# A change to a kernel

A Trainium2 kernel in Tile for eight cores. Each change is traced through the code before it is run; then its result is given, and at the end why.

## The inputs

From the reference program:

~~~python
kernel_name = 'mk_prb_d1_jaxref_r4_f24f47'
~~~

The reference program's inputs, by name, type and shape, before any split over the cores:

~~~text
L0_attn_x: bfloat16 [16, 1024, 256]
L0_attn_w_qkv: bfloat16 [768, 256]
L0_attn_b_qkv: bfloat16 [768]
L0_attn_w_out: bfloat16 [256, 256]
L0_attn_b_out: bfloat16 [256]
L0_ffn_base_w: bfloat16 [256, 256]
L0_ffn_base_b: bfloat16 [256]
L0_ffn_lora_A: bfloat16 [256, 8]
L0_ffn_lora_B: bfloat16 [8, 8, 256]
L0_ffn_router_w: bfloat16 [8, 256]
L0_ffn_router_b: bfloat16 [8]
~~~

## The kernel

This version passes the check below. Lines that stand in the diff are not repeated here, as marked.

~~~python
from collections import deque
import ml_dtypes
import numpy as np
import concourse.bass as bass
from concourse import mybir
F32 = mybir.dt.float32
BF = mybir.dt.bfloat16
AF = mybir.ActivationFunctionType
ALU = mybir.AluOpType
AX = mybir.AxisListType
PSUM = bass.MemoryType.PSUM
T, D, H, DH = 1024, 256, 16, 16
NBLK = T // 128
SWAP32 = [i ^ 1 for i in range(32)]
def input_shard_spec():
    return {"L0_attn_x": (("core_a", "core_b", "hbm"), None, None)}
def _rope_tables():
    inv = (1.0 / 10000.0 ** (np.arange(0, DH, 2, dtype=np.float32) / np.float32(DH))).astype(np.float32)
    ang = np.arange(T, dtype=np.float32)[None, :] * inv[:, None]
    cos, sin = np.cos(ang), np.sin(ang)
    ct = np.zeros((128, T), np.float32)
    st = np.zeros((128, T), np.float32)
    for p in range(128):
        i = (p % DH) // 2
        ct[p] = cos[i]
        st[p] = -sin[i] if p % 2 == 0 else sin[i]
    return ct.astype(ml_dtypes.bfloat16), st.astype(ml_dtypes.bfloat16)
def head_of(g, i):
    t, v = g // 2, g % 2
    return 8 * t + 2 * i + v
class K:
    pass
def kernel(tc, ins, outs):
    nc = tc.nc
    out = outs[0]
    x = ins["L0_attn_x"]
    ct_np, st_np = _rope_tables()
    ct_d = nc.inline_tensor(ct_np, name="rope_cos")
    st_d = nc.inline_tensor(st_np, name="rope_sin")
    id_d = nc.inline_tensor(np.eye(128, dtype=np.float32).astype(ml_dtypes.bfloat16), name="ident")
    msk = np.zeros((128, 2), np.float32)
    for p in range(128):
        msk[p, (p // DH) % 2] = 1.0
    mk_d = nc.inline_tensor(msk, name="headmask")
    ET = mybir.EngineType
# ... lines 46 to 52 stand in the diff
        tc.tile_pool(name="psM", bufs=1, space=PSUM) as psM,
        nc.allow_low_precision(reason="bf16 activations"),
        tc.manual_schedule(engines={ET.PE, ET.Activation, ET.DVE, ET.Pool, ET.SP}),
    ):
        xs = cp.tile([128, 16, D], BF, name="xs")
        xv = x.rearrange("b (k p) f -> p (b k) f", p=128)
        wq_raw = cp.tile([128, 6, D], BF, name="wq_raw")
        wqv = ins["L0_attn_w_qkv"].rearrange("(t p) d -> p t d", p=128)
        ident = cp.tile([128, 128], BF, name="ident")
        ct = cp.tile([128, T], BF, name="ct")
        st = cp.tile([128, T], BF, name="st")
        hm = cp.tile([128, 2], F32, name="hm")
        bqk_b = cp.tile([128, 4], BF, name="bqk_b")
        bv = cp.tile([128, D], BF, name="bv")
        br = cp.tile([128, 8], BF, name="br")
        wo_raw = cp.tile([128, 2, D], BF, name="wo_raw")
        bw_raw = cp.tile([128, 2, D], BF, name="bw_raw")
        AR = cp.tile([128, 2, 16], BF, name="AR")
# ... lines 71 to 86 stand in the diff
        nc.sync.dma_start(out=wo_raw[:], in_=ins["L0_attn_w_out"].rearrange("(t p) d -> p t d", p=128))
        nc.sync.dma_start(out=bw_raw[:], in_=ins["L0_ffn_base_w"].rearrange("(t p) d -> p t d", p=128))
        nc.sync.dma_start(out=rw_raw[:], in_=ins["L0_ffn_router_w"][:, :])
        nc.sync.dma_start(out=AR[:, :, 0:8], in_=ins["L0_ffn_lora_A"].rearrange("(k p) r -> p k r", p=128))
        nc.sync.dma_start(out=Bm_raw[:], in_=ins["L0_ffn_lora_B"].rearrange("e r d -> (e r) d"))
        nc.sync.dma_start(out=br[:], in_=ins["L0_ffn_router_b"][:].partition_broadcast(128))
        nc.sync.dma_start(out=bo2[:, 0, :], in_=ins["L0_attn_b_out"][:].unsqueeze(0))
        nc.sync.dma_start(out=bo2[:, 1, :], in_=ins["L0_ffn_base_b"][:].unsqueeze(0))
        eps = 1e-5
        half = cp.tile([128, 4], F32, name="half")
        nc.gpsimd.memset(half[:], -0.5)
        B = []
        for b in range(2):
            k = K()
            k.xnT = cp.tile([128, 2, T], BF, name=f"xnT{b}")
            k.mv = cp.tile([128, 8, 2], F32, name=f"mv{b}")
            k.rstd = cp.tile([128, 8], F32, name=f"rstd{b}")
            k.KT = [cp.tile([128, T], BF, name=f"KT{b}{t}") for t in range(2)]
# ... lines 105 to 111 stand in the diff
        every = cp.tile([128, 8, 16, D], BF, name="every")
        WT = cp.tile([128, 2, 768], BF, name="WT")
        WTs = cp.tile([128, 2, 512], BF, name="WTs")
        bqk = cp.tile([128, 4], F32, name="bqk")
        bqks = cp.tile([128, 4], F32, name="bqks")
        baseT = cp.tile([128, 2, D], BF, name="baseT")
        Wo = cp.tile([128, 4, D], BF, name="Wo")
        Bm = cp.tile([65, D], BF, name="Bm")
        wpad = cp.tile([128, 2, 4, 4, 32], BF, name="wpad")
        def ln_stats(b, js):
            k = B[b]
            for j in js:
# ... lines 124 to 161 stand in the diff
            for kt in range(2):
# ... lines 163 to 199 stand in the diff
                        lhsT=k.xnT[:, kt, 128 * j : 128 * j + 128],
                        rhs=WT[:, kt, 512:768],
                        start=kt == 0,
# ... lines 203 to 214 stand in the diff
                t, v = g // 2, g % 2
                src = wo_raw[:].rearrange("p n (t i v d) -> p n t i v d", t=2, i=4, v=2)[:, :, t, :, v, :]
                nc.gpsimd.tensor_copy(wpad[:, :, g, :, 0:16], src)
            bps = psM.tile([128, 2, 512], BF, name="M")
            for kt in range(2):
                for n in range(2):
                    nc.tensor.transpose(
                        bps[:, kt, 128 * n : 128 * n + 128], bw_raw[:, n, 128 * kt : 128 * kt + 128], ident[:]
                    )
                nc.tensor.transpose(
                    bps[:, kt, 256:264], rw_raw[:, 128 * kt : 128 * kt + 128], ident[0:8, 0:8]
                )
            nc.vector.tensor_copy(baseT[:], bps[:, :, 0:256])
            nc.vector.tensor_copy(AR[:, :, 8:16], bps[:, :, 256:264])
            yield 800
            ops = psM.tile([128, 4, D], BF, name="M")
            for g in range(4):
                for n in range(2):
                    nc.tensor.transpose(
                        ops[:, g, 128 * n : 128 * n + 128],
                        wpad[:, n, g, :, :].rearrange("p i d -> p (i d)"),
                        ident[:],
                    )
            nc.vector.tensor_copy(Wo[:], ops[:])
            yield 1100
            nc.vector.tensor_scalar(Bm[0:64, :], Bm_raw[:], 2.0, None, ALU.mult)
            nc.vector.tensor_tensor(Bm[64:65, :], bo2[:, 0, :], bo2[:, 1, :], ALU.add)
            yield 400
        def ffn(b):
            k = B[b]
            ps = psM.tile([128, 8, 16], F32, name="M")
            for j in range(8):
                for kt in range(2):
                    nc.tensor.matmul(
                        ps[:, j, :],
                        lhsT=k.xnT[:, kt, 128 * j : 128 * j + 128],
                        rhs=AR[:, kt, :],
                        start=kt == 0,
                        stop=kt == 1,
                    )
            lg = wp.tile([128, 8, 8], F32, name="lg")
            mid = wp.tile([128, 8, 8], F32, name="mid")
            nc.vector.tensor_tensor(
                lg[:], ps[:, :, 8:16], br[:].unsqueeze(1).broadcast_to([128, 8, 8]), ALU.add
            )
            nc.vector.tensor_copy(mid[:], ps[:, :, 0:8])
            mx = wp.tile([128, 8], F32, name="mx")
            nc.vector.tensor_reduce(mx[:], lg[:], AX.X, ALU.max)
            nc.vector.tensor_tensor(lg[:], lg[:], mx[:].unsqueeze(2).broadcast_to([128, 8, 8]), ALU.subtract)
            yield 800
            ge = wp.tile([128, 8, 8], F32, name="ge")
            nc.scalar.activation(ge[:], lg[:], AF.Exp)
            yield 0
            yield 1700
            sm = wp.tile([128, 8], F32, name="sm")
            nc.vector.tensor_reduce(sm[:], ge[:], AX.X, ALU.add)
            nc.vector.reciprocal(sm[:], sm[:])
            gb = wp.tile([128, 8, 8], BF, name="gb")
            nc.vector.tensor_tensor(gb[:], ge[:], sm[:].unsqueeze(2).broadcast_to([128, 8, 8]), ALU.mult)
            z = wp.tile([128, 8, 64], BF, name="z")
            nc.vector.tensor_tensor(
                z[:].rearrange("p j (e r) -> p j e r", e=8),
                gb[:].unsqueeze(3).broadcast_to([128, 8, 8, 8]),
                mid[:].unsqueeze(2).broadcast_to([128, 8, 8, 8]),
                ALU.mult,
            )
            yield 1200
            zp = psM.tile([64, 1024], BF, name="M")
            for j in range(8):
# ... lines 284 to 324 stand in the diff
                every[:, :, lo : lo + n, :],
                mine[:, lo : lo + n, :],
                remote_sem=cc.sems[si],
                repeat="R p b f -> S p R b f",
            )
            cc.wait_inc(cc.sems[si], inc, acquire=[every[:, :, lo : lo + n, :]])
        def store(lo, n, engs):
# ... lines 332 to 354 stand in the diff
                qs = max(q0, 128 * j)
                pcs.append((j, qs - q0, q0 + w - qs))
            res = []
            rest = pcs[:]
            while rest:
                first = rest.pop(0)
                cur, tot = [first], first[2]
                for p in rest[:]:
                    if tot + p[2] <= 512:
                        cur.append(p)
                        tot += p[2]
                        rest.remove(p)
                co, lst = 0, []
                for (j, qo, ww) in cur:
                    lst.append((j, qo, co, ww))
                    co += ww
                res.append(lst)
            return res
        pend = deque()
# ... lines 374 to 380 stand in the diff
            rc = wp.tile([128, 16], F32, name="rc")
            nc.vector.reciprocal(rc[:, 0:nb], t1[:, 0:nb, 16])
            o = On[g % 2]
            nc.vector.tensor_tensor(
                o[:, 0:nb, 0:16],
                t1[:, 0:nb, 0:16],
# ... lines 387 to 397 stand in the diff
            for ui, pieces in enumerate(spec):
                W = sum(p[3] for p in pieces)
                Ps = []
                for pr in range(2):
                    heads = (2 * pr, 2 * pr + 1)
                    s = psS.tile([128, 2, 512], F32, name="S")
                    for (j, qo, co, ww) in pieces:
                        for hi, i in enumerate(heads):
                            nc.tensor.matmul(
                                s[:, hi, co : co + ww],
                                lhsT=k.KT[t][32 * i : 32 * i + 32, 128 * j : 128 * j + 128],
                                rhs=k.Q[t][v][32 * i : 32 * i + 32, q0 + qo : q0 + qo + ww],
                                start=True,
                                stop=True,
                                tile_position=(32 * i, 0),
                            )
                    P = ppool.tile([128, 2, 512], BF, name="P")
                    nc.scalar.activation(P[:, :, 0:W], s[:, :, 0:W], AF.Exp, scale=0.25)
                    for (j, qo, co, ww) in pieces:
                        if 128 * j >= q0:
                            nc.gpsimd.affine_select(
                                P[:, :, co : co + 128],
                                P[:, :, co : co + 128],
                                pattern=[[0, 2], [1, 128]],
                                compare_op=ALU.is_ge,
                                fill=0.0,
                                base=0,
                                channel_multiplier=-1,
                            )
                    Ps.append(P)
                def pv(ui=ui, pieces=pieces, Ps=Ps):
                    if ui == 0:
                        accbox.append(psA.tile([128, 512], F32, name="A"))
                    acc = accbox[0]
                    for pi, (j, qo, co, ww) in enumerate(pieces):
                        for i in range(4):
                            h = head_of(g, i)
                            nc.tensor.matmul(
                                acc[32 * i : 32 * i + 32, qo : qo + ww],
                                lhsT=k.V[:, j, h, :],
                                rhs=Ps[i // 2][:, i % 2, co : co + ww],
                                start=ui == 0 and pi == 0,
                                stop=ui == nun - 1 and pi == len(pieces) - 1,
                                tile_position=(0, 32 * i),
# ... lines 442 to 467 stand in the diff
            nc.scalar.copy(two(WT), two(wps))
            sv = two(wps).rearrange("p k s (a two) -> p k s a two", two=2)
            dv = two(WTs).rearrange("p k s (a two) -> p k s a two", two=2)
# ... lines 471 to 578 stand in the diff
~~~

## The check

Each version is built for the chip and then run in the instruction-level simulator with its race detector on. The run must end, and the outputs must be finite and agree with the reference within bounds. A version can fail by a data race, a semaphore race, a deadlock, NaN or inf, wrong values, a read of memory that it has not written, or a refusal by the build. The simulator fills memory that was never written with NaN and refuses most reads of bytes that still belong to an earlier tile. Tile gives a tile its slot at its first write; tiles of one tag take their slots in the order in which the code first writes them, while other ready work may be reordered; a deadlock over slots is found when the kernel is built. The race detector takes semaphore waits and drains, with what follows from them, as order. Queue order serves between TensorE's matmuls and transposes, except in the row-tile case below; on another engine it does not order a compute instruction's write after an earlier compute instruction's read, whatever the distance. It also counts as data races, when nothing orders them, two engines on one PSUM bank and 32-partition quadrant, reads included; two matmuls from different row tiles of one tiling mode into one bank and quadrant; and two Pool instructions in which different Q7 cores both read or both write the same 16 partitions, the cores being counted from each operand's start partition. A wait on an engine's compute instruction covers its earlier compute instructions. Most reads of SBUF or PSUM bytes last written under another tensor's name are refused, padding included.

## Change 1, to the kernel above

~~~diff
--- before.py
+++ after.py
@@ -46,7 +46,7 @@
     with (
         tc.tile_pool(name="const", bufs=1) as cp,
         tc.tile_pool(name="work", bufs=2) as wp,
-        tc.tile_pool(name="prp", bufs=5) as prp,
+        tc.tile_pool(name="prp", bufs=3) as prp,
         tc.tile_pool(name="pp", bufs=7) as ppool,
         tc.tile_pool(name="psS", bufs=3, space=PSUM) as psS,
         tc.tile_pool(name="psA", bufs=1, space=PSUM) as psA,
@@ -71,16 +71,21 @@
         rw_raw = cp.tile([8, D], BF, name="rw_raw")
         Bm_raw = cp.tile([64, D], BF, name="Bm_raw")
         bo2 = cp.tile([1, 2, D], BF, name="bo2")
-        nc.sync.dma_start(out=xs[:, 0:4, :], in_=xv[:, 0:4, :])
-        nc.scalar.dma_start(out=wq_raw[:], in_=wqv)
-        nc.sync.dma_start(out=ident[:], in_=id_d[:, :])
+        nc.gpsimd.memset(ident[:], 1.0)
+        nc.gpsimd.affine_select(
+            ident[:], ident[:], pattern=[[1, 128]], compare_op=ALU.is_equal, fill=0.0, base=0, channel_multiplier=-1
+        )
+        nc.sync.dma_start(out=xs[:, 0:2, :], in_=xv[:, 0:2, :])
+        nc.scalar.dma_start(out=wq_raw[:, 0:4, :], in_=wqv[:, 0:4, :])
+        nc.sync.dma_start(out=ct[:], in_=ct_d[:, :])
         with nc.allow_non_contiguous_dma(reason="tiny bias"):
             nc.scalar.dma_start(
                 out=bqk_b[:], in_=ins["L0_attn_b_qkv"][0:512].rearrange("(t p) -> p t", p=128)
             )
-        nc.sync.dma_start(out=ct[:], in_=ct_d[:, :])
+        nc.sync.dma_start(out=st[:], in_=st_d[:, :])
         nc.scalar.dma_start(out=hm[:], in_=mk_d[:, :])
-        nc.sync.dma_start(out=st[:], in_=st_d[:, :])
+        nc.sync.dma_start(out=xs[:, 2:4, :], in_=xv[:, 2:4, :])
+        nc.sync.dma_start(out=wq_raw[:, 4:6, :], in_=wqv[:, 4:6, :])
         nc.sync.dma_start(out=bv[:], in_=ins["L0_attn_b_qkv"][512:768].partition_broadcast(128))
         for c in range(1, 4):
             nc.sync.dma_start(out=xs[:, 4 * c : 4 * c + 4, :], in_=xv[:, 4 * c : 4 * c + 4, :])
@@ -105,7 +110,7 @@
             k.Q = [[cp.tile([128, T], BF, name=f"Q{b}{t}{v}") for v in range(2)] for t in range(2)]
             k.V = cp.tile([128, 8, H, 32], BF, name=f"V{b}")
             k.zT = cp.tile([65, T], BF, name=f"zT{b}")
-            k.pre = [None] * 4
+            k.pre = [None] * 2
             B.append(k)
         On = [cp.tile([128, 16, 32], BF, name=f"On{i}") for i in range(2)]
         mine = cp.tile([128, 16, D], BF, name="mine")
@@ -124,38 +129,40 @@
                 stt = wp.tile([128, 6], F32, name="bn")
                 nc.vector.bn_stats(stt[:], xs[:, 8 * b + j, :])
                 nc.vector.bn_aggr(k.mv[:, j, :], stt[:])
-        def ln_rstd(b, c):
+        def ln_rstd(b, j0, n):
             k = B[b]
             vs = wp.tile([128, 4], F32, name="vs")
-            nc.gpsimd.tensor_scalar(vs[:], k.mv[:, 4 * c : 4 * c + 4, 1], eps, None, ALU.add)
-            nc.gpsimd.tensor_tensor(k.rstd[:, 4 * c : 4 * c + 4], vs[:], half[:], ALU.pow)
+            nc.gpsimd.tensor_scalar(vs[:, 0:n], k.mv[:, j0 : j0 + n, 1], eps, None, ALU.add)
+            nc.gpsimd.tensor_tensor(k.rstd[:, j0 : j0 + n], vs[:, 0:n], half[:, 0:n], ALU.pow)
         def ln_apply(b, j, o):
             k = B[b]
             nc.vector.tensor_scalar(
                 o, xs[:, 8 * b + j, :], k.mv[:, j, 0:1], k.rstd[:, j : j + 1], ALU.subtract, ALU.mult
             )
-        def xn_transpose(ps, xn, js):
-            for j in js:
-                for kt in range(2):
-                    nc.tensor.transpose(
-                        ps[:, kt, 128 * j : 128 * j + 128], xn[:, j, 128 * kt : 128 * kt + 128], ident[:]
-                    )
-        def ln_chunk(b, c):
+        def ln_seg(b, j0, n):
             k = B[b]
             xn = wp.tile([128, 4, D], BF, name="xn")
-            ln_stats(b, range(4 * c, 4 * c + 2))
-            yield 800
-            ln_stats(b, range(4 * c + 2, 4 * c + 4))
-            ln_rstd(b, c)
-            yield 800
-            for j in range(4):
-                ln_apply(b, 4 * c + j, xn[:, j, :])
-            yield 800
-            ps = psM.tile([128, 2, 512], BF, name="M")
-            xn_transpose(ps, xn, range(4))
-            nc.vector.tensor_copy(k.xnT[:, :, 512 * c : 512 * c + 512], ps[:])
-            yield 1100
-        def qk_mm(b, c, t, isk, swapped, p):
+            ln_stats(b, range(j0, j0 + n // 2))
+            yield 200 * n
+            ln_stats(b, range(j0 + n // 2, j0 + n))
+            ln_rstd(b, j0, n)
+            yield 200 * n
+            for j in range(n):
+                ln_apply(b, j0 + j, xn[:, j, :])
+            yield 260 * n
+            for j1 in range(0, n, 2):
+                ps = psM.tile([128, 2, 512], BF, name="M")
+                for j in range(2):
+                    for kt in range(2):
+                        nc.tensor.transpose(
+                            ps[:, kt, 128 * j : 128 * j + 128],
+                            xn[:, j1 + j, 128 * kt : 128 * kt + 128],
+                            ident[:],
+                        )
+                a = 128 * (j0 + j1)
+                nc.vector.tensor_copy(k.xnT[:, :, a : a + 256], ps[:, :, 0:256])
+                yield 600
+        def qk_mm(b, j0, n, t, isk, swapped, p):
             k = B[b]
             col = 128 * t + (256 if isk else 0)
             w = WTs if swapped else WT
@@ -163,37 +170,40 @@
                 nc.tensor.matmul(
                     p,
                     lhsT=w[:, kt, col : col + 128],
-                    rhs=k.xnT[:, kt, 512 * c : 512 * c + 512],
+                    rhs=k.xnT[:, kt, 128 * j0 : 128 * (j0 + n)],
                     start=kt == 0,
                     stop=kt == 1,
                 )
-        def qk_chunk(b, c, t, isk):
+        def qk_seg(b, j0, n, t, isk):
             k = B[b]
             bi = (2 if isk else 0) + t
-            sl = slice(512 * c, 512 * c + 512)
+            sl = slice(128 * j0, 128 * (j0 + n))
+            w = 128 * n
             p1 = psM.tile([128, 512], F32, name="M")
-            qk_mm(b, c, t, isk, False, p1[:])
+            qk_mm(b, j0, n, t, isk, False, p1[:, 0:w])
             t1 = wp.tile([128, 512], BF, name="t1")
-            nc.vector.scalar_tensor_tensor(t1[:], p1[:], bqk[:, bi : bi + 1], ct[:, sl], ALU.add, ALU.mult)
-            yield 680
+            nc.vector.scalar_tensor_tensor(
+                t1[:, 0:w], p1[:, 0:w], bqk[:, bi : bi + 1], ct[:, sl], ALU.add, ALU.mult
+            )
+            yield 200 * n
             p2 = psM.tile([128, 512], F32, name="M")
-            qk_mm(b, c, t, isk, True, p2[:])
+            qk_mm(b, j0, n, t, isk, True, p2[:, 0:w])
             t2 = wp.tile([128, 512], BF, name="t2")
-            nc.vector.scalar_tensor_tensor(t2[:], p2[:], bqks[:, bi : bi + 1], st[:, sl], ALU.add, ALU.mult)
+            nc.vector.scalar_tensor_tensor(
+                t2[:, 0:w], p2[:, 0:w], bqks[:, bi : bi + 1], st[:, sl], ALU.add, ALU.mult
+            )
             if isk:
-                nc.vector.tensor_tensor(k.KT[t][:, sl], t1[:], t2[:], ALU.add)
-                yield 1000
+                nc.vector.tensor_tensor(k.KT[t][:, sl], t1[:, 0:w], t2[:, 0:w], ALU.add)
             else:
-                nc.vector.tensor_tensor(t1[:], t1[:], t2[:], ALU.add)
-                yield 1000
+                nc.vector.tensor_tensor(t1[:, 0:w], t1[:, 0:w], t2[:, 0:w], ALU.add)
                 for v in range(2):
-                    nc.vector.tensor_scalar(k.Q[t][v][:, sl], t1[:], hm[:, v : v + 1], None, ALU.mult)
-                yield 540
-        def v_pair(b, j2):
+                    nc.gpsimd.tensor_scalar(k.Q[t][v][:, sl], t1[:, 0:w], hm[:, v : v + 1], None, ALU.mult)
+            yield 260 * n
+        def v_pair(b, j0):
             k = B[b]
             ps = psM.tile([128, 2, D], F32, name="M")
             for jj in range(2):
-                j = 2 * j2 + jj
+                j = j0 + jj
                 for kt in range(2):
                     nc.tensor.matmul(
                         ps[:, jj, :],
@@ -203,12 +213,12 @@
                         stop=kt == 1,
                     )
             nc.vector.tensor_tensor(
-                k.V[:, 2 * j2 : 2 * j2 + 2, :, 0:16],
+                k.V[:, j0 : j0 + 2, :, 0:16],
                 ps[:].rearrange("p j (h d) -> p j h d", h=H),
                 bv[:].rearrange("p (h d) -> p h d", h=H).unsqueeze(1).broadcast_to([128, 2, H, DH]),
                 ALU.add,
             )
-            yield 620
+            yield 750
         def prep_rest():
             nc.gpsimd.memset(wpad[:], 0.0)
             for g in range(4):
@@ -284,41 +294,32 @@
                 nc.tensor.transpose(zp[:, 128 * j : 128 * j + 128], z[:, j, :], ident[:])
             nc.vector.tensor_copy(k.zT[0:64, :], zp[:])
             yield 1100
-            for j2 in range(4):
-                ps = psM.tile([128, 2, D], F32, name="M")
-                for jj in range(2):
-                    j = 2 * j2 + jj
-                    tk = slice(128 * j, 128 * j + 128)
-                    for kt in range(2):
-                        nc.tensor.matmul(
-                            ps[:, jj, :], lhsT=k.xnT[:, kt, tk], rhs=baseT[:, kt, :], start=kt == 0, stop=False
-                        )
-                    nc.tensor.matmul(ps[:, jj, :], lhsT=k.zT[:, tk], rhs=Bm[:], start=False, stop=True)
-                k.pre[j2] = prp.tile([128, 2, D], F32, name="pre")
-                nc.vector.tensor_tensor(
-                    k.pre[j2][:], ps[:], xs[:, 8 * b + 2 * j2 : 8 * b + 2 * j2 + 2, :], ALU.add
+            for j in range(8):
+                ps = psM.tile([128, D], F32, name="M")
+                tk = slice(128 * j, 128 * j + 128)
+                for kt in range(2):
+                    nc.tensor.matmul(
+                        ps[:], lhsT=k.xnT[:, kt, tk], rhs=baseT[:, kt, :], start=kt == 0, stop=False
+                    )
+                nc.tensor.matmul(ps[:], lhsT=k.zT[:, tk], rhs=Bm[:], start=False, stop=True)
+                if j % 4 == 0:
+                    k.pre[j // 4] = prp.tile([128, 4, D], F32, name="pre")
+                nc.vector.tensor_tensor(k.pre[j // 4][:, j % 4, :], ps[:], xs[:, 8 * b + j, :], ALU.add)
+                yield 600
+        def oproj(b, OT, j):
+            k = B[b]
+            ps = psM.tile([128, D], F32, name="M")
+            off = 128 * (j % 4)
+            for g in range(4):
+                nc.tensor.matmul(
+                    ps[:],
+                    lhsT=OT[g][:, off : off + 128],
+                    rhs=Wo[:, g, :],
+                    start=g == 0,
+                    stop=g == 3,
                 )
-                yield 640
-        def oproj(b, q0, OT, j0, n):
-            k = B[b]
-            ps = psM.tile([128, 2, D], F32, name="M")
-            for jj in range(n):
-                off = 128 * (j0 + jj) - q0
-                for g in range(4):
-                    nc.tensor.matmul(
-                        ps[:, jj, :],
-                        lhsT=OT[g][:, off : off + 128],
-                        rhs=Wo[:, g, :],
-                        start=g == 0,
-                        stop=g == 3,
-                    )
-            for jj in range(n):
-                pass
-            o = j0 % 2
-            nc.vector.tensor_tensor(
-                mine[:, 8 * b + j0 : 8 * b + j0 + n, :], ps[:, 0:n, :], k.pre[j0 // 2][:, o : o + n, :], ALU.add
-            )
-            yield 640
+            nc.vector.tensor_tensor(mine[:, 8 * b + j, :], ps[:], k.pre[j // 4][:, j % 4, :], ALU.add)
+            yield 700
         ov = out.rearrange("(r b) (k p) f -> p r (b k) f", b=2, p=128)
         def send(cc, si, lo, n):
             inc = cc.remote_dma_broadcast_einops(
@@ -332,23 +333,49 @@
             for r in range(8):
                 engs[r % len(engs)].dma_start(out=ov[:, r, lo : lo + n, :], in_=every[:, r, lo : lo + n, :])
         misc = deque()
+        done = set()
         budget = [0.0]
+        def add(key, cost, gen):
+            misc.append([key, cost, gen])
+        def step():
+            try:
+                return next(misc[0][2])
+            except StopIteration:
+                done.add(misc.popleft()[0])
+                return 0
         def pump(amount):
-            budget[0] = min(budget[0] + amount, 2500.0)
+            budget[0] = min(budget[0] + amount, 1500.0)
             while misc and budget[0] > 0:
-                try:
-                    budget[0] -= next(misc[0])
-                except StopIteration:
-                    misc.popleft()
-        def pump_all():
-            while misc:
-                try:
-                    next(misc[0])
-                except StopIteration:
-                    misc.popleft()
+                budget[0] -= step()
+        def need(keys):
+            while misc and any(m[0] in keys for m in misc):
+                step()
         def drain(gen):
             for _ in gen:
                 pass
+        def load():
+            return sum(m[1] for m in misc)
+        SEGS = [[(0, 2), (2, 2), (4, 4)], [(0, 4), (4, 4)]]
+        def add_seg(b, j0, n, what):
+            for it in what:
+                if it == "ln":
+                    add(("ln", b, j0), 660 * n + 300 * n, ln_seg(b, j0, n))
+                elif it[0] == "v":
+                    for jj in range(0, n, 2):
+                        add(("v", b, j0), 750, v_pair(b, j0 + jj))
+                else:
+                    t = int(it[1])
+                    add((it[0], b, j0, t), 460 * n, qk_seg(b, j0, n, t, it[0] == "k"))
+        def keys_s(b, q0, w, t):
+            r = []
+            for j0, n in SEGS[b]:
+                if 128 * j0 < q0 + w:
+                    r.append(("k", b, j0, t))
+                    if 128 * (j0 + n) > q0:
+                        r.append(("q", b, j0, t))
+            return r
+        def keys_v(b, jmax):
+            return [("v", b, j0) for j0, n in SEGS[b] if j0 <= jmax]
         def units(q0, w):
             pcs = []
             for j in range((q0 + w) // 128):
@@ -374,7 +401,7 @@
         def flush_pv(n):
             while len(pend) > n:
                 pend.popleft()()
-        def normalize(acc, w, OT, g):
+        def normalize(acc, q0, w, OT, g):
             nb = w // 32
             t1 = wp.tile([128, 16, 32], F32, name="nt")
             nc.vector.transpose(t1[:, 0:nb, :].rearrange("p a b -> p (a b)"), acc[:, 0:w])
@@ -387,11 +414,14 @@
                 rc[:, 0:nb].unsqueeze(2).broadcast_to([128, nb, 16]),
                 ALU.mult,
             )
-            OT[g] = wp.tile([128, 512], BF, name=f"OT{g}")
-            nc.vector.transpose(OT[g][:, 0:w], o[:, 0:nb, :].rearrange("p a b -> p (a b)"))
-        def group(b, q0, w, g, rate, OT, after=None):
+            if g not in OT:
+                OT[g] = wp.tile([128, 512], BF, name=f"OT{g}")
+            lo = q0 % 512
+            nc.vector.transpose(OT[g][:, lo : lo + w], o[:, 0:nb, :].rearrange("p a b -> p (a b)"))
+        def group(b, q0, w, g, rate, OT):
             k = B[b]
             t, v = g // 2, g % 2
+            need(keys_s(b, q0, w, t))
             spec = units(q0, w)
             accbox = []
             nun = len(spec)
@@ -442,26 +472,31 @@
                                 skip_group_check=True,
                             )
                     if ui == nun - 1:
-                        normalize(acc, w, OT, g)
-                        if after is not None:
-                            after(g)
+                        normalize(acc, q0, w, OT, g)
+                pv.norm = ui == nun - 1
+                pv.v = keys_v(b, max(p[0] for p in pieces))
                 pend.append(pv)
                 r = rate * W / 512.0
-                pump(r / 2)
+                if len(pend) > 2:
+                    need(pend[0].v)
+                    if not pend[0].norm:
+                        pump(r / 2)
+                        r = r / 2
                 flush_pv(2)
-                pump(r / 2)
+                pump(r)
         k0 = B[0]
-        ln_stats(0, range(4))
-        ln_rstd(0, 0)
+        ln_stats(0, range(2))
+        ln_rstd(0, 0, 2)
         xn = wp.tile([128, 4, D], BF, name="xn")
-        for j in range(4):
+        for j in range(2):
             ln_apply(0, j, xn[:, j, :])
         wps = psS.tile([128, 2, 1024], BF, name="S")
-        for t in (0, 2, 1, 3, 4, 5):
-            for kt in range(2):
-                nc.tensor.transpose(
-                    wps[:, kt, 128 * t : 128 * t + 128], wq_raw[:, t, 128 * kt : 128 * kt + 128], ident[:]
-                )
+        def wt_transpose(ts):
+            for t in ts:
+                for kt in range(2):
+                    nc.tensor.transpose(
+                        wps[:, kt, 128 * t : 128 * t + 128], wq_raw[:, t, 128 * kt : 128 * kt + 128], ident[:]
+                    )
         def wt_evac(t):
             def two(ap):
                 return ap[:, :, 0:512].rearrange("p k (s c) -> p k s c", s=2)[:, :, :, 128 * t : 128 * t + 128]
@@ -471,108 +506,116 @@
             for kt in range(2):
                 nc.scalar.copy(dv[:, kt, :, :, 0], sv[:, kt, :, :, 1])
                 nc.scalar.copy(dv[:, kt, :, :, 1], sv[:, kt, :, :, 0])
+        wt_transpose((0, 2, 1, 3))
         wt_evac(0)
         nc.gpsimd.tensor_copy(bqk[:], bqk_b[:])
         nc.vector.stream_shuffle(bqks[:], bqk[:], SWAP32)
-        nc.gpsimd.memset(k0.V[:, 0:4, :, 16:32], 1.0)
+        nc.gpsimd.memset(k0.V[:, 0:2, :, 16:32], 1.0)
+        xp = [psM.tile([128, 512], BF, name="M"), psA.tile([128, 512], BF, name="A")]
+        for j in range(2):
+            for kt in range(2):
+                nc.tensor.transpose(
+                    xp[kt][:, 128 * j : 128 * j + 128], xn[:, j, 128 * kt : 128 * kt + 128], ident[:]
+                )
+        nc.vector.tensor_copy(k0.xnT[:, 0, 0:256], xp[0][:, 0:256])
+        nc.scalar.copy(k0.xnT[:, 1, 0:256], xp[1][:, 0:256])
+        s1 = psS.tile([128, 2, 512], F32, name="S")
+        s2 = psS.tile([128, 2, 512], F32, name="S")
+        a1 = psA.tile([128, 512], F32, name="A")
+        a2 = psM.tile([128, 512], F32, name="M")
+        pq = (s1[:, 0, 0:256], s2[:, 0, 0:256])
+        pk = (a1[:, 0:256], a2[:, 0:256])
+        for isk, (p1, p2) in ((False, pq), (True, pk)):
+            qk_mm(0, 0, 2, 0, isk, False, p1)
+            qk_mm(0, 0, 2, 0, isk, True, p2)
+        for isk, (p1, p2) in ((False, pq), (True, pk)):
+            bi = 2 if isk else 0
+            t1 = wp.tile([128, 512], BF, name="t1")
+            t2 = wp.tile([128, 512], BF, name="t2")
+            nc.vector.scalar_tensor_tensor(
+                t1[:, 0:256], p1, bqk[:, bi : bi + 1], ct[:, 0:256], ALU.add, ALU.mult
+            )
+            nc.scalar.activation(t2[:, 0:256], p2, AF.Identity, bias=bqks[:, bi : bi + 1])
+            nc.vector.tensor_tensor(t2[:, 0:256], t2[:, 0:256], st[:, 0:256], ALU.mult)
+            if isk:
+                nc.vector.tensor_tensor(k0.KT[0][:, 0:256], t1[:, 0:256], t2[:, 0:256], ALU.add)
+            else:
+                nc.vector.tensor_tensor(t1[:, 0:256], t1[:, 0:256], t2[:, 0:256], ALU.add)
+                for v in range(2):
+                    nc.gpsimd.tensor_scalar(
+                        k0.Q[0][v][:, 0:256], t1[:, 0:256], hm[:, v : v + 1], None, ALU.mult
+                    )
+        wt_evac(1)
+        wt_transpose((4, 5))
+        nc.scalar.copy(WT[:, :, 512:768], wps[:, :, 512:768])
         for o in On:
             nc.gpsimd.memset(o[:], 0.0)
-        xps = psM.tile([128, 2, 512], BF, name="M")
-        xn_transpose(xps, xn, range(4))
-        nc.vector.tensor_copy(k0.xnT[:, 0, 0:512], xps[:, 0, :])
-        nc.scalar.copy(k0.xnT[:, 1, 0:512], xps[:, 1, :])
-        def qk_fast(t):
-            sq = psS.tile([128, 2, 512], F32, name="S")
-            sk = psS.tile([128, 2, 512], F32, name="S")
-            for isk, s in ((False, sq), (True, sk)):
-                bi = (2 if isk else 0) + t
-                qk_mm(0, 0, t, isk, False, s[:, 0, :])
-                qk_mm(0, 0, t, isk, True, s[:, 1, :])
-                t1 = wp.tile([128, 512], BF, name="t1")
-                t2 = wp.tile([128, 512], BF, name="t2")
-                nc.vector.scalar_tensor_tensor(
-                    t1[:], s[:, 0, :], bqk[:, bi : bi + 1], ct[:, 0:512], ALU.add, ALU.mult
-                )
-                nc.scalar.activation(t2[:], s[:, 1, :], AF.Identity, bias=bqks[:, bi : bi + 1])
-                nc.vector.tensor_tensor(t2[:], t2[:], st[:, 0:512], ALU.mult)
-                if isk:
-                    nc.vector.tensor_tensor(k0.KT[t][:, 0:512], t1[:], t2[:], ALU.add)
-                else:
-                    nc.vector.tensor_tensor(t1[:], t1[:], t2[:], ALU.add)
-                    nc.scalar.activation(k0.Q[t][0][:, 0:512], t1[:], AF.Copy, scale=hm[:, 0:1])
-                    nc.vector.tensor_scalar(k0.Q[t][1][:, 0:512], t1[:], hm[:, 1:2], None, ALU.mult)
-        qk_fast(0)
-        wt_evac(1)
-        nc.scalar.copy(WT[:, :, 512:768], wps[:, :, 512:768])
+        nc.gpsimd.memset(k0.V[:, 2:8, :, 16:32], 1.0)
         with tc.collective(replica_groups=[list(range(8))], shared_outs=[every[:]], sems=5) as cc:
-            def run_chunk(b, q0, w, rate, OT, after=None, hook=None):
+            def ndu(q0, w):
+                return sum(sum(p[3] for p in u) for u in units(q0, w)) / 512.0 * 4
+            def run_chunk(b, q0, w, OT, extra=0, hook=None):
+                rate = (load() + extra) / ndu(q0, w)
                 for g in range(4):
-                    group(b, q0, w, g, rate, OT, after)
+                    group(b, q0, w, g, rate, OT)
                     if hook is not None:
                         hook(g)
-            OTs = [{} for _ in range(5)]
-            misc.append(v_pair(0, 0))
-            misc.append(v_pair(0, 1))
-            misc.append(qk_chunk(0, 0, 1, True))
-            misc.append(qk_chunk(0, 0, 1, False))
-            misc.append(ln_chunk(0, 1))
-            misc.append(qk_chunk(0, 1, 0, True))
-            misc.append(qk_chunk(0, 1, 0, False))
-            misc.append(v_pair(0, 2))
-            misc.append(v_pair(0, 3))
-            misc.append(qk_chunk(0, 1, 1, True))
-            misc.append(qk_chunk(0, 1, 1, False))
-            nc.gpsimd.memset(k0.V[:, 4:8, :, 16:32], 1.0)
-            run_chunk(0, 0, 512, 1400, OTs[0])
-            pump_all()
+            def send_item(key, si, lo, n):
+                def gen():
+                    yield 2500
+                    send(cc, si, lo, n)
+                    store(lo, n, [nc.sync])
+                    yield 0
+                add(key, 2500, gen())
+            OTs = [{} for _ in range(6)]
+            add_seg(0, 0, 2, ["v", "k1", "q1"])
+            add_seg(0, 2, 2, ["ln", "k0", "q0", "v"])
+            run_chunk(0, 0, 256, OTs[0])
+            add_seg(0, 2, 2, ["k1", "q1"])
+            add_seg(0, 4, 4, ["ln", "k0", "q0"])
+            run_chunk(0, 256, 256, OTs[0])
             for b in range(2):
                 nc.gpsimd.memset(B[b].zT[64:65, :], 1.0)
             nc.gpsimd.memset(B[1].V[:, :, :, 16:32], 1.0)
-            misc.append(prep_rest())
-            misc.append(ln_chunk(1, 0))
-            misc.append(ln_chunk(1, 1))
-            misc.append(ffn(0))
-            def hook0(g):
-                if g == 0:
-                    for j2 in range(2):
-                        misc.append(oproj(0, 0, OTs[0], 2 * j2, 2))
-                    for c in range(2):
-                        for t in range(2):
-                            misc.append(qk_chunk(1, c, t, True))
-                            misc.append(qk_chunk(1, c, t, False))
-                    for j2 in range(4):
-                        misc.append(v_pair(1, j2))
-            run_chunk(0, 512, 512, 1250, OTs[1], hook=hook0)
-            pump_all()
-            send(cc, 0, 0, 4)
-            store(0, 4, [nc.sync])
+            add_seg(0, 4, 4, ["v", "k1", "q1"])
+            add_seg(1, 0, 4, ["ln"])
+            add_seg(1, 4, 4, ["ln", "k0", "q0", "v"])
+            add_seg(1, 0, 4, ["k0", "v"])
+            add("prep", 2300, prep_rest())
+            add(("ffn", 0), 11000, ffn(0))
+            run_chunk(0, 512, 512, OTs[1], extra=-5000)
+            add_seg(1, 0, 4, ["k1"])
+            add_seg(1, 4, 4, ["k1", "q1"])
+            for j in range(2):
+                add(("o", 0, j), 700, oproj(0, OTs[0], j))
+            for j in range(2, 4):
+                add(("o", 0, j), 700, oproj(0, OTs[0], j))
+            send_item(("s", 0), 0, 0, 4)
             def hook1(g):
                 if g == 0:
-                    for j2 in range(2):
-                        misc.append(oproj(0, 512, OTs[1], 4 + 2 * j2, 2))
-                    misc.append(ffn(1))
-                if g == 1:
-                    send(cc, 1, 4, 4)
-                    store(4, 4, [nc.sync])
-            run_chunk(1, 512, 512, 1000, OTs[2], hook=hook1)
-            pump_all()
+                    for j in range(4, 8):
+                        add(("o", 0, j), 700, oproj(0, OTs[1], j))
+                    send_item(("s", 1), 1, 4, 4)
+                    add(("ffn", 1), 11000, ffn(1))
+                    add_seg(1, 0, 4, ["q0", "q1"])
+            run_chunk(1, 512, 512, OTs[2], extra=19000, hook=hook1)
             def hook2(g):
                 if g == 0:
-                    for j2 in range(2):
-                        misc.append(oproj(1, 512, OTs[2], 4 + 2 * j2, 2))
+                    for j in range(4, 8):
+                        add(("o", 1, j), 700, oproj(1, OTs[2], j))
+                    send_item(("s", 2), 2, 12, 4)
+            run_chunk(1, 0, 384, OTs[3], extra=5300, hook=hook2)
+            def hook3(g):
+                if g == 0:
+                    need([m[0] for m in misc])
                 if g == 2:
-                    send(cc, 2, 12, 4)
-                    store(12, 4, [nc.sync])
-            run_chunk(1, 0, 384, 800, OTs[3], hook=hook2)
-            pump_all()
-            def hook3(g):
-                if g == 2:
-                    for j0, n in ((0, 2), (2, 1)):
-                        drain(oproj(1, 0, OTs[3], j0, n))
+                    for j in range(3):
+                        drain(oproj(1, OTs[3], j))
+                if g == 3:
                     send(cc, 3, 8, 3)
                     store(8, 3, [nc.sync])
-            run_chunk(1, 384, 128, 800, OTs[4], hook=hook3)
+            run_chunk(1, 384, 128, OTs[3], hook=hook3)
             flush_pv(0)
-            drain(oproj(1, 384, OTs[4], 3, 1))
+            drain(oproj(1, OTs[3], 3))
             send(cc, 4, 11, 1)
             store(11, 1, [nc.sync, nc.scalar])
~~~

### Trace

1. Hunks in order.
- Pool `prp`: 5 to 3 bufs.
- Loads: `ident` is built on Pool; `xs` and `wq_raw` loads are split.
- `k.pre` has two entries, each a `[128,4,D]` tile.
- LN, QK and V work in segments `(j0,n)`; tags `xn`, `vs`, `t1`, `t2`, `M`. Q masking moves to Pool.
- `ffn` and `oproj` go one 128-row block at a time.
- `misc` holds keyed items; `need` forces them.
- `normalize` writes a column range of a shared `OT[g]`.
- The prologue covers 256 columns, using tags `S`, `A`, `M`.
- The schedule has five chunks, and `send_item` enters the queue.

2. `ident`: memset to 1.0, then `affine_select` with value `i - p`, `is_equal`, fill 0. The diagonal keeps 1. Both instructions are on Pool over partitions 0-127, so each core rereads only its own partitions, and Tile tracks the dependency. All 128 columns are written before any transpose.

3. SBUF bytes per partition, padded to 32. Constants before the per-batch tiles total 20,416. Each batch takes 26,720 (xnT 4096, KT 4096, Q 8192, V 8192, zT 2048, mv 64, rstd 32), so two take 53,440. `On` 2048, `mine` 8192, `every` 65,536, WT 3072, WTs 2048, bqk and bqks 64, baseT 1024, Wo 2048, Bm 512 and wpad 2048 bring it to 160,448. `work` is 12,352 × 2 = 24,704, `pp` is 14,336, `prp` is 3 × 4096 = 12,288. The total is 211,776. The Trainium skill's SBUF page gives 224 KiB less 16 KiB, which is about 208 KiB. It fits with about 1,200 bytes left; small builder constants are not printed.

4. Prologue PSUM. Banks: `S` 3×2, `A` 1, `M` 1, eight in all. Is a slot wanted before its holder can finish? `wps` takes S slot 0, `s1` and `s2` the others. `xp[0]` on M and `xp[1]` on A are evacuated by DVE and ACT before `a2` and `a1` are written. ACT runs `wt_evac(0)`, the xnT copy, two `Identity` activations, `wt_evac(1)`, then the 512:768 copy. PE transposes tiles 4 and 5 after the four projections and, of ACT, needs only its earlier reads of `wps`. A later S tile in the slot of `wps` waits for that last copy, which waits for nothing later. No cycle. The four projections sit in four different banks, so no `start` clears a neighbour.

5. Is any K, Q or V read before its writer is emitted? `need` only forces keys present in `misc`.
- (0,0,256): k and q of (0,0) at t=0 come from the prologue; k1, q1 and v are queued.
- (0,256,256): k0, q0 and v of (0,2) were queued earlier, k1 and q1 just before.
- (0,512,512): k0 and q0 of (0,4) were queued before; v, k1, q1 are added.
- (1,512,512): k0 for both segments, q0 of (1,4) and both v were queued in the previous chunk; k1 and q1 just before.
- (1,0,384) and (1,384,128): q0 and q1 of (1,0) come from `hook1`.

V is forced by `need(pend[0].v)` before each pop, and each call pops one. Columns 16:32 of V are memset for 0:2, then 2:8, then batch 1. The final `flush_pv(0)` comes after `need([m[0] for m in misc])`.

6. `OT{g}` has two slots. `OTs[2][0]` takes the slot of `OTs[0][0]`, so all four `oproj(0, OTs[0], j)` should be emitted before that write; otherwise it could wait on matmuls which, through the single M slot, depend on later DVE work. The budget must be run.
- Chunk 1: load 7100, `ndu` 3, rate 2367, 1775 per group, capped at 1500. It ends at budget -690 with v(0,2) emitted.
- Chunk 2: load 10,110 (the finished v(0,2) still counts 750), real cost 9360. The queue empties with 60 left.
- Chunk 3: load 34,680 less 5000 gives 29,680, budget 29,740. Items before `ffn(0)` cost 23,680; its first part costs 4800, reaching 28,480. Three block steps reach 30,280, so five remain (3000) and the budget is -540.
- Chunk 4: `ffn` still counts 11,000, so load is 21,820, plus 19,000, over 26: rate 1570.

The queue holds 3000, then 5520 of k1/q1, then the four `oproj`. The fourth starts once the running budget passes 3000 + 5520 + 2100 = 10,620.

7. When is `OTs[2][0]` written? Group 0 has 7 units, widths summing to 6.5 × 512. Its last unit is popped in unit 1 of group 1, where `if not pend[0].norm` skips the early pump. Before that, 7.5 × 1570 - 540 = 11,235 has been pumped. One whole pump, at unit 1 of group 0, can lose at most 70 to the 1500 cap. 11,165 still exceeds 10,620, so all four are emitted in time. The margin is less than one item.

8. `OTs[3]` replaces `OTs[1]`. Its four `oproj` are queued at `hook1`; chunk 4 pumps 40,280 net against about 32,400 queued, so they are out before chunk 5 normalizes. At `hook1`, pend holds only units of chunk 4, so every `OTs[1][g]` exists; at `hook2` the same holds for `OTs[2]`. At `hook3` g==2, groups 0 to 2 of the last chunk have popped both leftovers of chunk 5 and the unit of g=0, so columns 0:384 of every `OTs[3][g]` are written. The last chunk writes 384:512, disjoint.

9. `pre`: four tiles, three slots. The fourth, the second tile of batch 1, needs the first freed. Its readers `oproj(0,·,0..3)` stand ahead of `ffn(1)` in the FIFO. Each row block of a tile is written before its own `oproj` reads it.

10. PV flags: `start` falls on j=0, whose piece covers all of w in each chunk (256, 256, 512, 384, 128). Later pieces accumulate. Score matmuls of the two row tiles of a pair go to `s[:, 0]` and `s[:, 1]`, different banks. The transpose in `normalize` reads only `acc[:, 0:w]`; w is a multiple of 32, and nb=12 fits.

11. Pool `tensor_scalar` reads `t1` and `hm` and writes Q, all SBUF; no PSUM operand reaches Pool. Sends use `sems` 0 to 4 once each, in the same order on every core: 0 to 2 through the FIFO, all emitted by `hook3` g==0, then 3 and 4. `send_item` follows the `oproj` that fill its rows of `mine`. The inner workings of `cc` are not printed.

12. Weighing: no fault was found. Riskiest are the reuse of the `OT{g}` slot by `OTs[2]`, closed by `oproj(0, OTs[0], j)` queued before `run_chunk(1, 512, 512, ...)` with 11,165 against 10,620, and the about 1,200 bytes of SBUF left. If the forecast errs, a slot deadlock or a space refusal is likeliest. The version should pass.

Verdict before the run: it passes the check (chance of passing: 77 in 100).

### Result

The version passed the check.

## Why change 1 passed

A near version deadlocked:

~~~text
concourse.bass_interp.DeadlockException: Deadlock detected!
Tile OT0_998 (needed by I-999, InstStreamTranspose from kernel.py::418) is waiting for a slot of tag 'OT0' (without tag= or offset=, a tile's tag is its name) of pool 'work' (bufs=2); all of that tag's slots are held by OT0_377, OT0_609.
If the tiles on a line above must be live at the same time, raise bufs= for their tag or give some of them another tag.
Core 0, ins I-1002, InstBNStats from kernel.py::130 deadlocked waiting for instruction I-999, InstStreamTranspose from kernel.py::418 to start in instruction I-1002
[cut]
~~~

From that version to this one (the hunks that bear on the fault; 4 others are left out):

~~~diff
--- before.py
+++ after.py
@@ -415,6 +415,8 @@
                 ALU.mult,
             )
-            OT[g] = wp.tile([128, 512], BF, name=f"OT{g}")
-            nc.vector.transpose(OT[g][:, 0:w], o[:, 0:nb, :].rearrange("p a b -> p (a b)"))
+            if g not in OT:
+                OT[g] = wp.tile([128, 512], BF, name=f"OT{g}")
+            lo = q0 % 512
+            nc.vector.transpose(OT[g][:, lo : lo + w], o[:, 0:nb, :].rearrange("p a b -> p (a b)"))
         def group(b, q0, w, g, rate, OT):
             k = B[b]
@@ -572,5 +574,5 @@
             add_seg(0, 2, 2, ["k1", "q1"])
             add_seg(0, 4, 4, ["ln", "k0", "q0"])
-            run_chunk(0, 256, 256, OTs[1])
+            run_chunk(0, 256, 256, OTs[0])
             for b in range(2):
                 nc.gpsimd.memset(B[b].zT[64:65, :], 1.0)
@@ -582,26 +584,26 @@
             add("prep", 2300, prep_rest())
             add(("ffn", 0), 11000, ffn(0))
-            run_chunk(0, 512, 512, OTs[2], extra=-5000)
+            run_chunk(0, 512, 512, OTs[1], extra=-5000)
             add_seg(1, 0, 4, ["k1"])
             add_seg(1, 4, 4, ["k1", "q1"])
             for j in range(2):
-                add(("o", 0, j), 700, oproj(0, 0, OTs[0], j))
+                add(("o", 0, j), 700, oproj(0, OTs[0], j))
             for j in range(2, 4):
-                add(("o", 0, j), 700, oproj(0, 256, OTs[1], j))
+                add(("o", 0, j), 700, oproj(0, OTs[0], j))
             send_item(("s", 0), 0, 0, 4)
             def hook1(g):
                 if g == 0:
                     for j in range(4, 8):
-                        add(("o", 0, j), 700, oproj(0, 512, OTs[2], j))
+                        add(("o", 0, j), 700, oproj(0, OTs[1], j))
                     send_item(("s", 1), 1, 4, 4)
                     add(("ffn", 1), 11000, ffn(1))
                     add_seg(1, 0, 4, ["q0", "q1"])
-            run_chunk(1, 512, 512, OTs[3], extra=19000, hook=hook1)
+            run_chunk(1, 512, 512, OTs[2], extra=19000, hook=hook1)
             def hook2(g):
                 if g == 0:
                     for j in range(4, 8):
-                        add(("o", 1, j), 700, oproj(1, 512, OTs[3], j))
+                        add(("o", 1, j), 700, oproj(1, OTs[2], j))
                     send_item(("s", 2), 2, 12, 4)
-            run_chunk(1, 0, 384, OTs[4], extra=5300, hook=hook2)
+            run_chunk(1, 0, 384, OTs[3], extra=5300, hook=hook2)
             def hook3(g):
                 if g == 0:
~~~

The tightest place is the `OT{g}` tag of pool `work`, which has two slots. Its first reader, `oproj(0, OTs[0], j)`, is queued only after `run_chunk(0, 512, 512, OTs[1], extra=-5000)`, so chunks 1 to 3 must need at most two tiles per `g`.

This version keeps to that with `if g not in OT:` and `lo = q0 % 512`. Chunks (0,0,256) and (0,256,256) fill columns 0:256 and 256:512 of one `OTs[0][g]`, and chunk 3 takes the second slot. `OTs[2][0]` then wants the slot of `OTs[0][0]`, with all four readers already emitted: 11,165 of budget against 10,620.

The near version gave each of these chunks its own dictionary and allocated in every `normalize`. Its chunk 3 wrote a third tile while the readers of the first two were still to be queued after that chunk. The message fits: `OT0_998` waits, the slots are held by `OT0_377` and `OT0_609`, likely those of the first two chunks, and a later `InstBNStats` waits behind the transpose.

The deciding rule is the message's: a tile waits until a slot of its tag is free. The code shows that no reader came in time. The build stopped there, so nothing reached a chip.

The trace in hindsight. The forecast was right. Steps 6 and 7 decided it: they asked whether every `oproj(0, OTs[0], j)` precedes the write of `OTs[2][0]`, the hazard that sank the near version.

Two counts in it are wrong, neither of which changes the verdict. Step 1 says the schedule has five chunks, but `run_chunk` is called six times, as step 5 lists. Step 10 gives five widths and leaves out the second chunk of 512, for which its argument holds just as well.

Recounted: chunk 1 ends at -690, chunk 2 at 60, chunk 3 at -540; 40,820 / 26 = 1570; 7.5 × 1570 - 540 = 11,235, less 70 is 11,165. Step 3's bytes also add up to 211,776.

The pass settles the two doubts of step 12, the slot order and the roughly 1,200 bytes left, with the unprinted builder constants included. Step 11 rested on `cc` internals that are not printed; the run raised nothing there. How the schedule fares if an `oproj` slips past the write is not run for this version.

To carry over. When a change splits work into more chunks that allocate from one tag, count the tiles first written before the first tile's last reader is emitted and compare with `bufs`; where a budgeted queue emits that reader, run the budget by hand.
